# A change to a kernel

A Trainium2 kernel in raw Bass. Each change is traced through the code before it is run; then its result is given, and at the end why.

## The inputs

From the reference program:

~~~python
kernel_name = 'mk_xattn_ffn_d2_seqx_r4_fc6c06'
~~~

The reference program's inputs, by name, type and shape:

~~~text
x: float32 [128, 128, 256]
ctx_1024: float32 [128, 128, 256]
mask_1x1xSxS2_ik1: int32 [1, 1, 128, 128]
L0_xattn_w_q: float32 [256, 256]
L0_xattn_b_q: float32 [256]
L0_xattn_w_k: float32 [256, 256]
L0_xattn_b_k: float32 [256]
L0_xattn_w_v: float32 [256, 256]
L0_xattn_b_v: float32 [256]
L0_xattn_w_o: float32 [256, 256]
L0_xattn_b_o: float32 [256]
L0_ffn_Wg: float32 [256, 8]
L0_ffn_bg: float32 [8]
L0_ffn_W1: float32 [8, 256, 1024]
L0_ffn_b1: float32 [8, 1024]
L0_ffn_W2: float32 [8, 1024, 256]
L0_ffn_b2: float32 [8, 256]
L1_xattn_Wv: float32 [16, 16]
L1_xattn_Wk: float32 [16, 16]
L1_xattn_Wq: float32 [16, 16]
L1_xattn_Wo: float32 [256, 256]
L1_xattn_bo: float32 [256]
L1_ffn_W_fc: float32 [1024, 256]
L1_ffn_W_proj: float32 [256, 1024]
~~~

## The kernel

This version passes the check below. Parts that the changes do not touch are left out, as marked.

~~~python
from contextlib import ExitStack
import numpy as np
import concourse.bass as bass
from concourse import mybir
F32 = mybir.dt.float32
F16 = mybir.dt.float16
BF16 = mybir.dt.bfloat16
I32 = mybir.dt.int32
U32 = mybir.dt.uint32
ALU = mybir.AluOpType
ACT = mybir.ActivationFunctionType
AX = mybir.AxisListType
P = 128
S = 128
D = 256
KB = D // P
HEADS = 16
DK = D // HEADS
PAIR = 2
QB = HEADS // 2
EXP = 8
HID = 1024
HB = HID // P
EPS = 1e-5
LN_X, CTX_X, W_X, QK_X, Y_X, H_X = 10, 6, 8, 6, 6, 6
PARTS = 3
CHUNKS = 4
# ... lines 28 to 33 stand in the diff
def p2(e):
    return float(2.0 ** e)
class Unit:
    def __init__(self, base, off):
        self.base, self.off = base, off
        self.slot, self.slot4 = off % 2, off % 4
        self.static = isinstance(base, int)
        self.no = base * LOOP + off
        self.turn = base * (LOOP // 2) + off // 2
    def back(self, lag):
        return Unit(self.base, self.off - lag)
    def of(self, buffers):
        return buffers[self.no % len(buffers)]
class Sig:
    def __init__(self, sem, per=1):
        self.sem, self.per = sem, per
    def wait(self, eng, unit, k=None):
        k = self.per if k is None else k
        v = unit.no * self.per + k
        if unit.static and v <= 0:
            return
        eng.wait_ge(self.sem, v)
class DmaSig:
    def __init__(self, sems, n=1):
        self.sems, self.n = sems, n
    def inc(self, dma, unit):
        dma.then_inc(self.sems[unit.slot], 16)
    def wait(self, eng, unit):
        if unit.static and unit.no < 0:
            return
# ... lines 64 to 74 stand in the diff
        self.at = {u[0]: i for i, u in enumerate(users)}
    def wait(self, eng, name, unit):
        n = self.at[name]
        step = unit.off + self.users[n][1]
        for m in range(n - 1, n - 1 - 8 * len(self.users), -1):
            _, lag, freed, k = self.users[m % len(self.users)]
            before = Unit(unit.base, step + m // len(self.users) - lag)
            if unit.static and not 0 <= before.off < self.count:
                continue
            freed.wait(eng, before, k)
            return
class Kit:
    def __init__(self, nc, ctx, stage, whole=None):
        self.nc, self.ctx, self.stage, self.whole, self.sems = nc, ctx, stage, whole or self, []
    def sb(self, name, shape, dt):
        return self.ctx.enter_context(self.nc.sbuf_tensor(f"{self.stage}_{name}", shape, dt))
    def ps(self, name, banks=1):
        return self.ctx.enter_context(self.nc.psum_tensor(f"{self.stage}_{name}", [P, 512 * banks], F32))
    def sem(self, name):
        self.whole.sems.append(self.nc.alloc_semaphore(name=f"{self.stage}_{name}"))
        return self.whole.sems[-1]
    def end_phase(self):
        self.nc.clear_and_free_semaphores(self.sems)
        self.nc.all_engine_barrier()
    def sig(self, name, per=1):
        return Sig(self.sem(name), per)
    def dsig(self, name, n=1):
        return DmaSig([self.sem(f"{name}_a"), self.sem(f"{name}_b")], n)
def three_passes(eng, out, l_hi, l_lo, r_hi, r_lo, start, stop):
    eng.matmul(out, l_hi, r_hi, start=start, stop=False)
    eng.matmul(out, l_hi, r_lo, start=False, stop=False)
    return eng.matmul(out, l_lo, r_hi, start=False, stop=stop)
# ... lines 107 to 141 left out
        out[name] = tuple(k.sb(f"{name}_{x}", [P, n_in // P, n_out], F16) for x in ("hi", "lo"))
# ... lines 143 to 147 left out
    bank = [kk.ps(f"prep_ps{i}") for i in range(2)]
    for name, w, tr in mats:
        r, n = w.shape
        hi, lo = out[name]
# ... lines 152 to 168 left out
    s_ld, s_t, s_hi, s_lo, s_row, s_clear = (kk.sem(f"prep_{x}") for x in ("ld", "t", "hi", "lo", "row", "clear"))
    def jobs():
        for n, (blocks, hi, lo) in enumerate(turned):
            yield bank[n % 2][:, 0:len(blocks) * P], hi, lo, n + 1
        for src, hi, lo in plain + biases:
            yield src, hi, lo, 0
    count = len(turned) + len(plain) + len(biases)
    def sync(sp):
        for to, src in loads:
            sp.dma_start(to, src).then_inc(s_ld, 16)
# ... lines 179 to 192 left out
    def tensor(pe):
        pe.wait_ge(c["s_ident"], c["ident_ready"])
        pe.wait_ge(s_ld, 16 * len(loads))
        for n, (blocks, hi, lo) in enumerate(turned):
            if n >= 2:
                pe.wait_ge(s_lo, n - 1)
            for j, x in enumerate(blocks):
                m = pe.transpose(bank[n % 2][:, j * P:(j + 1) * P], x, c["ident"][:, :])
            m.then_inc(s_t, 1)
    def scalar(act):
        act.wait_ge(s_ld, 16 * len(loads))
        for src, hi, lo, t in jobs():
            if t:
                act.wait_ge(s_t, t)
            act.activation(hi, src, ACT.Copy, scale=p2(W_X)).then_inc(s_hi, 1)
    def vector(v):
        v.wait_ge(s_ld, 16 * len(loads))
        for n, (src, hi, lo, t) in enumerate(jobs()):
            v.wait_ge(s_hi, n + 1)
            v.scalar_tensor_tensor(out=lo, in0=src, scalar=p2(W_X), in1=hi, op0=ALU.mult,
                                   op1=ALU.subtract).then_inc(s_lo, 1)
# ... lines 214 to 217 left out
    hi, lo = kk.sb("bv_hi", [P, KB, P], F16), kk.sb("bv_lo", [P, KB, P], F16)
    bank = kk.ps("bv_ps")
    s_ld, s_v, s_pe = (kk.sem(f"bv_{x}") for x in ("ld", "v", "pe"))
    def sync(sp):
        sp.dma_start(column[:, :, :], io["L0_xattn_b_v"].rearrange("o (b p) -> p b o", p=P),
                     allow_slow_non_contiguous=True).then_inc(s_ld, 16)
        sp.dma_start(given[:, :], io["L0_xattn_b_o"].to_broadcast([P, D])).then_inc(s_ld, 16)
    def tensor(pe):
        s_lo, count = ready
        pe.wait_ge(s_lo, count)
        pe.wait_ge(s_v, 3)
        for kb in range(KB):
            m = three_passes(pe, bank[:, 0:D], hi[:, kb, :], lo[:, kb, :], w["wo"][0][:, kb, :], w["wo"][1][:, kb, :],
                             kb == 0, kb == KB - 1)
        m.then_inc(s_pe, 1)
# ... lines 233 to 244 left out
class Norm:
    def __init__(self, k, name, c, ticks_v, ticks_g, valid, products=2):
# ... lines 247 to 250 left out
        self.st = [k.sb(f"{name}_st{i}", [P, PAIR, 6], F32) for i in range(2)]
# ... lines 252 to 294 left out
    def apply_act(self, act, u, x):
        s = u.slot
        self.s_nb.wait(act, u)
        for a in range(PAIR):
            act.activation(self.xn[s][:, a, :], x[:, a, :], ACT.Identity, bias=self.nb[s][:, a:a + 1],
                           scale=self.rs[s][:, a:a + 1]).then_inc(self.s_xn.sem, 1)
    def split_rows(self, g, u, to, s_high, done):
# ... lines 302 to 307 left out
        g.tensor_tensor(to[:, :, 1, :], self.xn[s][:, :, :], to[:, :, 0, :], ALU.subtract).then_inc(done.sem, 1)
    def apply(self, g, u, x):
# ... lines 310 to 312 left out
        for a in range(PAIR):
            g.tensor_scalar(self.xn[s][:, a, :], x[:, a, :], self.mv[s][:, a, 0:1],
                            self.rs[s][:, a:a + 1], ALU.subtract, ALU.mult).then_inc(self.s_xn.sem, 1)
def transpose_pair(pe, bank, x, ident):
    for kb in range(KB):
        for a in range(PAIR):
            at = (kb * PAIR + a) * P
            m = pe.transpose(bank[:, at:at + P], x[:, a, kb * P:(kb + 1) * P], ident)
# ... lines 321 to 323 left out
def rows_out(sp, dst, rows):
    return sp.dma_start(dst.rearrange("(a s) n -> s a n", a=PAIR), rows.rearrange("p a w d -> p a (w d)"))
def columns_in(sp, to, src):
# ... lines 327 to 333 stand in the diff
    NX = 10
    HB2 = 2 * CH
    exp_scale = p2(-2 * QK_X) * (DK ** -0.5 if first else D ** -0.5)
    x_in, x_out, h_out = (io["x"], io["x1"], io["h"]) if first else (io["x2"], io["x3"], io["h3"])
    with ExitStack() as ctx:
        k = Kit(nc, ctx, f"{k0.stage}_loop", k0.whole)
        two = lambda name, shape, dt: [k.sb(f"{name}{i}", shape, dt) for i in range(2)]
        four = lambda name, shape, dt: [k.sb(f"{name}{i}", shape, dt) for i in range(4)]
# ... lines 342 to 349 stand in the diff
        mx = two("mx", [P, PAIR, HEADS], F32)
        nm = two("nm", [P, PAIR, HEADS], F32)
        m3 = two("m3", [P, PAIR, P], F16)
        mT = two("mT", [P, PAIR, S], F16)
        pt = (two if first else four)("pt", [P, HB2, S], F32)
        cut_by = () if first else CUT_BY_MIN + CUT_BY_PRODUCT
# ... lines 356 to 364 left out
        ring3 = [k.ps(f"ring{i}") for i in range(3)]
        score_bank = k.ps("score", 2)
        score_t_bank = k.ps("scoreT", 2)
        av_bank = k.ps("av")
# ... lines 369 to 373 left out
        d_x, d_c, d_xt = k.dsig("d_x"), k.dsig("d_c"), k.dsig("d_xt")
        d_q, d_k, d_x1, d_h = k.dsig("d_q"), k.dsig("d_k"), k.dsig("d_x1"), k.dsig("d_h")
        d_m, d_mp = k.dsig("d_m"), k.dsig("d_mp", 2)
        d_stq, d_stk = k.dsig("d_stq", 6), k.dsig("d_stk", 6 if first else 2)
        d_ct = k.dsig("d_ct")
        g = lambda name, per=1: k.sig(name, per)
        s_tx, s_tc, s_xh, s_xl, s_ch, s_cl = g("s_tx"), g("s_tc"), g("s_xh"), g("s_xl"), g("s_ch"), g("s_cl")
        s_q, s_k, s_v, s_qh, s_ql, s_kh, s_kl, s_ve = (g(n) for n in "s_q s_k s_v s_qh s_ql s_kh s_kl s_vev".split())
        s_s, s_mx, s_st, s_e, s_av = (g(n, NP) for n in "s_s s_mx s_st s_e s_av".split())
        s_ye, s_yt, s_rec, s_yn = (g(n, PAIR) for n in "s_ye s_yt s_rec s_yn".split())
# ... lines 384 to 387 left out
        s_late = k.sem("s_late")
        if first:
            plan = [(3, "t_x"), (8, "t_y"), (3, "q"), (7, "y0"), (2, "t_c"), (3, "k"), (5, "t_max"), (3, "v"),
                    (7, "y1"), (8, "o")]
            shared = (("t_x", "y0", "y1"), ("t_y", "t_c", "t_max", "v"), ("q", "k", "o"))
        else:
            plan = [(8, "t_y"), (4, "t_max"), (1, "q"), (7, "y1"), (6, "y0"), (8, "o")]
            shared = ((), ("t_max", "q", "o"), ("t_y", "y1", "y0"))
        read = {"y0": (s_yn, 1), "y1": (s_yn, 2), "t_y": (s_yl, 1), "o": (s_x1, 1), "t_max": (s_mte, 1),
                "t_x": (s_xl, 1), "q": (s_ql, 1), "k": (s_kl, 1), "v": (s_ve, 1),
                "t_c": (s_cl, 1)}
        ring, bank_of = {}, {}
        for i, products in enumerate(shared):
# ... lines 401 to 406 stand in the diff
        def cut(eng, n):
            with_min = n in CUT_BY_MIN
            def go(u):
                if with_min:
                    s_e.wait(eng, u, n + 1)
                else:
                    s_x[n].wait(eng, u)
                keep, op = (w["keep_min"], ALU.min) if with_min else (w["keep"], ALU.mult)
                p_n = pt[n][:, :, :]
                eng.tensor_tensor(p_n, p_n, keep[:, :].unsqueeze(1).to_broadcast([P, HB2, S]), op).then_inc(s_cut[n].sem, 1)
# ... lines 417 to 422 left out
        with nc.Block() as block:
            @block.sync
            def _(sp):
                def load_x(u):
                    ln0.s_xn.wait(sp, u.back(2))
                    s_x1.wait(sp, u.back(NX))
                    d_x.inc(sp.dma_start(u.of(xin)[:, :, :], xv[u.no]), u)
                def load_xT(u):
                    s_q.wait(sp, u.back(2))
# ... lines 432 to 483 left out
                def stack_k(u):
                    if u.static and u.no < len(kS):
                        sp.wait_ge(s_fill, len(m3) + 2 * (u.no + 1))
# ... lines 487 to 501 left out
                def place_max(u):
                    d_m.wait(sp, u)
                    for hh in range(2):
                        src = md[u.slot].rearrange("(i h b) n -> h i b n", i=PARTS, h=2)[hh]
                        at = 64 * hh + 3 * DK
                        d_mp.inc(sp.dma_start(qS[u.slot4][at:at + PARTS, :, :], src), u)
                if first:
                    tasks = [(5, place_max), (3, stack_k), (2, store_q), (9, store_x1), (0, load_x), (4, store_ct),
                             (4, store_max), (9, store_h), (0, load_c), (2, store_k), (2, stack_q)]
# ... lines 511 to 525 stand in the diff
                    p.memset(t, value).then_inc(s_fill, 1)
                    p.wait_ge(s_fill, n)
                for n, t in enumerate(m3):
                    fill(t[:, :, :], 0.0, n + 1)
                def fill_k(i):
                    for n, at in enumerate((32, 96), len(m3) + 2 * i + 1):
# ... lines 532 to 535 left out
                def maxima(u):
                    s = u.slot
                    s_mx.wait(p, u)
# ... lines 539 to 542 left out
                    def then(ins):
                        n[0] += 1
                        ins.then_inc(s_m3.sem, 1)
                        if n[0] < s_m3.per:
                            s_m3.wait(p, u, n[0])
                            settle(p, ticks_g)
# ... lines 549 to 554 left out
                def ctx_as_v(u):
                    d_c.wait(p, u)
                    s_av.wait(p, u.back(4))
# ... lines 558 to 567 left out
                def bias_x(u):
# ... lines 569 to 571 left out
                    p.tensor_tensor(x, x, w["bo_b"][:, :].unsqueeze(1).to_broadcast([P, PAIR, D]),
                                    ALU.add).then_inc(s_xb.sem, 1)
# ... lines 574 to 576 left out
                def rows1(u):
                    d_h.wait(p, u.back(2))
                    ln1.split_rows(p, u, hr[u.slot], s_hrh, s_hr)
                if first:
# ... lines 581 to 587 stand in the diff
                def free(name, u):
                    bank_of[name].wait(pe, name, u)
                def t_x(u):
# ... lines 591 to 654 left out
                    def go(u):
                        s_mx.wait(pe, u, n)
                        for hh in range(2):
                            pe.matmul(score_bank[:, hh * 512:(hh + 1) * 512], c["identb"][:, :], w["mask"][:, :], start=True,
                                      stop=False, skip_group_check=True)
# ... lines 660 to 683 left out
                    def go(u):
                        s_e.wait(pe, u, n)
                        for hh in range(2):
                            pe.matmul(score_t_bank[:, hh * 512:(hh + 1) * 512], c["identb"][:, :], w["maskT"][:, :],
                                      start=True, stop=False, skip_group_check=True)
# ... lines 689 to 710 left out
                def y_rows(a):
                    def go(u):
                        s_ye.wait(pe, u, a + 1)
                        free(f"y{a}", u)
                        for ch in range(CHUNKS):
                            at = slice(ch * P, (ch + 1) * P)
                            m = pe.transpose(ring[f"y{a}"][:, at], yE[u.slot][:, a, at], ident)
                        m.then_inc(s_yt.sem, 1)
# ... lines 719 to 729 left out
                if first:
                    tasks = [(3, make["t_x"]), (8, make["t_y"]), (7, av(2)), (5, score(3)), (7, score_t(3)),
# ... lines 732 to 735 left out
                else:
                    tasks = [(6, av(0)), (3, score(0)), (8, make["t_y"]), (5, mask_score_t(0)), (4, make["t_max"]),
                             (5, score_t(0)), (3, mask_score(1)), (6, av(1)), (3, score(1)), (5, score_t(1)),
# ... lines 739 to 745 stand in the diff
                    def go(u):
                        after.wait(act, u)
                        for f, ago in freed:
                            f.wait(act, u.back(ago))
                        act.activation(slot_of(dst, u)[:, 0, :, :], v4(src), ACT.Copy, scale=scale).then_inc(done.sem, 1)
# ... lines 751 to 754 left out
                def hi_q(u):
                    s_q.wait(act, u)
                    d_q.wait(act, u.back(2))
                    act.activation(qk[u.slot][:, 0, :, :], v4(ring["q"][:, :]), ACT.Copy,
                                   scale=p2(QK_X - LN_X - W_X)).then_inc(s_qh.sem, 1)
                def hi_k(u):
                    s_k.wait(act, u)
                    d_k.wait(act, u.back(2))
                    act.activation(qk[u.slot][:, 2, :, :], v4(ring["k"][:, :]), ACT.Copy,
                                   scale=p2(QK_X - CTX_X - W_X)).then_inc(s_kh.sem, 1)
                def copy_v(u):
                    s_v.wait(act, u)
                    s_av.wait(act, u.back(4))
                    act.activation(vx[u.slot4][:, :, :, 0:DK],
                                   ring["v"][:, :].rearrange("p (a h d) -> p a h d", a=PAIR, d=DK), ACT.Copy,
                                   scale=p2(-CTX_X - W_X)).then_inc(s_ve.sem, 1)
# ... lines 771 to 775 left out
                def expo(n):
                    def go(u):
                        s_st.wait(act, u, n + 1)
                        s_av.wait(act, u, n + 1 - len(pt))
                        if n in cut_by and n in CUT_BY_PRODUCT:
                            act.activation(pt[n][:, :, :], score_t_bank[:, :].rearrange("p (j n) -> p j n", j=HB2),
                                           ACT.Relu, scale=-exp_scale).then_inc(s_e.sem, 1)
                            return
                        act.activation(pt[n % len(pt)][:, :, :], score_t_bank[:, :].rearrange("p (j n) -> p j n", j=HB2),
                                       ACT.Exp, scale=exp_scale).then_inc(s_e.sem, 1)
                    return go
                def expo_under(n):
                    def go(u):
                        s_e.wait(act, u, n + 1)
                        act.activation(pt[n][:, :, :], pt[n][:, :, :], ACT.Exp, scale=-1.0).then_inc(s_x[n].sem, 1)
                    return go
                def copy_y(a):
                    def go(u):
                        s_av.wait(act, u, 2 * (a + 1))
                        s_yt.wait(act, u.back(2), a + 1)
                        act.activation(yE[u.slot][:, a, :], av_bank[:, :], ACT.Copy).then_inc(s_ye.sem, 1)
                    return go
# ... lines 798 to 800 left out
                if first:
                    tasks = [(5, copy_y(0)), (1, hi_x), (6, hi_y), (5, expo(3)), (1, hi_q), (0, hi_c), (5, copy_y(1)),
                             (4, expo(0)), (3, copy_max), (1, hi_k), (4, expo(1)), (4, expo(2)), (1, copy_v),
                             (7, norm1)]
# ... lines 805 to 811 stand in the diff
                    v.memset(t[:, :, :, DK:2 * DK], 1.0).then_inc(s_ones, 1)
                def lo_part(done, src, dst, w0, after, freed, scale):
                    def go(u):
                        after.wait(v, u)
                        for f, ago in freed:
                            f.wait(v, u.back(ago))
                        v.scalar_tensor_tensor(out=slot_of(dst, u)[:, w0 + 1, :, :], in0=v4(src), scalar=scale,
                                               in1=slot_of(dst, u)[:, w0, :, :], op0=ALU.mult,
                                               op1=ALU.subtract).then_inc(done.sem, 1)
# ... lines 821 to 826 left out
                def norm0_stats(u):
                    d_x.wait(v, u)
                    ln0.stats(v, u, u.of(xin))
                def add_x(u):
# ... lines 831 to 833 left out
                    else:
                        d_x.wait(v, u)
                    d_x1.wait(v, u.back(2))
# ... lines 837 to 844 left out
                def row_max(n):
                    a, g4 = n // 2, n % 2
                    def go(u):
                        s_s.wait(v, u, n + 1)
                        if n == 0:
                            s_m3.wait(v, u.back(2))
                        to = mx[u.slot][:, a, :].rearrange("p (h g j) -> p h g j", h=2, g=2)[:, :, g4, :]
                        v.tensor_reduce(to, score_bank[:, :].rearrange("p (h j n) -> p h j n", h=2, j=CH), AX.X,
                                        ALU.max).then_inc(s_mx.sem, 1)
                    return go
                def norm_y(a):
                    def go(u):
# ... lines 857 to 862 left out
                        v.tensor_tensor(yn[u.slot][:, a, :].rearrange("p (b hh d) -> p hh b d", hh=2, d=DK),
                                        y[:, :, 0:DK].rearrange("p (hh b) d -> p hh b d", hh=2),
                                        r.to_broadcast([P, 2, QB, DK]), ALU.mult).then_inc(s_yn.sem, 1)
                    return go
                if first:
                    tasks = [(7, norm_y(0)), (3, lo_k), (4, row_max(0)), (7, norm_y(1)), (4, row_max(1)), (8, add_x),
                             (4, row_max(2)), (2, lo_x), (4, row_max(3)), (7, lo_y), (2, lo_q), (1, norm0_stats),
                             (1, lo_c), (8, norm1_stats)]
                else:
# ... lines 872 to 878 stand in the diff
        out = bank[:, a * EXP:(a + 1) * EXP]
        at = slice(a * S, (a + 1) * S)
        for kb in range(KB):
            three_passes(pe, out, hT[:, 0, kb, at], hT[:, 1, kb, at], hi[:, kb, :], lo[:, kb, :], kb == 0, False)
        m = pe.matmul(out, c["ones10"][:, 0:S], w["bg"][:, :], start=False, stop=True)
    return m
def late_views(region):
    part = [region[:, i * HID:(i + 1) * HID].bitcast(F16) for i in range(4)]
    wf = tuple(t.rearrange("p (b n) -> p b n", b=KB) for t in part[0:2])
    wp = tuple(t.rearrange("p (b n) -> p b n", b=HB) for t in part[2:4])
    return {"wf": wf, "wp": wp}
def late_pieces(io):
    pieces = []
    for name, to in (("L1_ffn_W_fc", "wfr"), ("L1_ffn_W_proj", "wpr")):
        rows, cols = io[name].shape
# ... lines 894 to 924 left out
    more = [kk.sb(f"expert_raw{i}", [P, HID], F32) for i in range(4)]
# ... lines 926 to 933 left out
    bank = kk.ps("b1_ps")
    s_ld = s_first + [kk.sem(f"expert_ld{i}") for i in range(len(more))]
    s_hi, s_lo, s_b, s_t, s_i = (kk.sem(f"expert_{x}") for x in ("hi", "lo", "b", "t", "i"))
# ... lines 937 to 951 left out
    def tensor(pe):
        pe.wait_ge(s_h, 16)
        gate_products(pe, gate_bank, late, c, h0).then_inc(s_gp, 1)
        pe.wait_ge(s_b, 16)
        pe.transpose(bank[:, 0:EXP * HB], b1r[:, :], c["ident"][0:EXP * HB, 0:EXP * HB]).then_inc(s_t, 1)
# ... lines 957 to 960 left out
    def low(v, some):
        for i in some:
            hi, lo = jobs[i]
            v.wait_ge(s_hi, i + 1)
            v.scalar_tensor_tensor(out=lo, in0=view(i), scalar=p2(W_X), in1=hi, op0=ALU.mult,
                                   op1=ALU.subtract).then_inc(s_lo, 1)
# ... lines 967 to 978 left out
        idx, units = w["idx"], listed.shape[1]
# ... lines 980 to 986 left out
    at = idx[0:1, bass.ds(row, 1), cols].rearrange("p o n -> p (o n)")
    _, values = nc.values_load_multi_w_load_instructions(at, engines=[eng.engine], min_val=0, max_val=EXP - 1,
                                                         skip_runtime_bounds_check_because="VectorE has clamped them")
    return values
def experts(nc, k0, c, w, late, io, n_seq, spare):
    units = n_seq // PAIR
    NC = PAIR * 2 * 2
    with ExitStack() as ctx:
        k = Kit(nc, ctx, f"{k0.stage}_loop", k0.whole)
        two = lambda name, shape, dt: [k.sb(f"{name}{i}", shape, dt) for i in range(2)]
        hT = two("moe_h", [P, 2, KB, PAIR * S], F16)
# ... lines 998 to 1010 left out
        NB = 3
        hid_bank = [k.ps(f"hid{i}") for i in range(NB)]
        def hid(u, n):
            return hid_bank[(u.no * NC + n) % NB]
        y_bank = [[k.ps(f"moe_y{a}{ex}") for ex in range(2)] for a in range(PAIR)]
# ... lines 1016 to 1020 left out
        d_h, d_x, d_o, d_xr = k.dsig("m_h"), k.dsig("m_x"), k.dsig("m_o"), k.dsig("m_xr")
# ... lines 1022 to 1024 left out
        s_m1, s_ge, s_hi, s_lo, s_m2 = (k.sig(f"m_{n}", NC) for n in "m1 ge hi lo m2".split())
# ... lines 1026 to 1037 left out
                def load(u):
                    s_m1.wait(sp, u.back(2))
                    d_h.inc(columns_in(sp, hT[u.slot][:, :, :, :], io["h"][u.no]), u)
                    if u.no == 0:
                        sp.dma_start(w["b2"], io["L0_ffn_b2"].rearrange("(o e) d -> o (e d)", o=1).to_broadcast([P, EXP * D])
                                     ).then_inc(s_b2, 16)
                    s_x2.wait(sp, u.back(2))
                    d_x.inc(sp.dma_start(x1[u.slot][:, :, :], x1v[u.no]), u)
# ... lines 1046 to 1058 left out
                def store(u):
                    s_xb.wait(sp, u)
                    d_o.inc(sp.dma_start(x2v[u.no], x2[u.slot][:, :, :]), u)
# ... lines 1062 to 1301 left out
    def scalar(act):
        act.wait_ge(s_pe, 1)
        act.activation(w["wa"][0][:, 0, :], b1[:, 0:P], ACT.Copy, scale=p2(W_X)).then_inc(s_a, 1)
        act.wait_ge(s_pe, 3)
        act.activation(w["wo"][0][:, :, :], v4(b3[:, :]), ACT.Copy, scale=p2(W_X)).then_inc(s_a, 1)
# ... lines 1307 to 1332 left out
F_X = 4
STEPS, BETA, FIRE = 5, 0.9, 1.0
# ... lines 1335 to 1337 left out
    for _ in range(STEPS):
# ... lines 1339 to 1342 left out
def spike_steps():
    least = []
    for n in range(1, STEPS + 1):
        lo, hi = 0, int(np.array(4.0 * FIRE, np.float32).view(np.uint32))
        while hi - lo > 1:
            mid = (lo + hi) // 2
            if spikes_of(np.array(mid, np.uint32).view(np.float32)) >= n:
                hi = mid
            else:
# ... lines 1352 to 1509 stand in the diff
        for name in ("x1", "x2", "x3"):
            io[name] = nc.dram_tensor(f"{name}_scratch", (n_seq, S, D), F32, kind="Internal").ap()
        for name in ("h", "xn", "h3"):
            io[name] = nc.dram_tensor(f"{name}_scratch", (n_seq // PAIR, PAIR * S, 2 * D), F16, kind="Internal").ap()
        io["ks"] = nc.dram_tensor("ks_scratch", (n_seq // PAIR, 2, 3 * DK, QB, PAIR * S), F16, kind="Internal").ap()
        io["wfr"] = nc.dram_tensor("wfr_scratch", (2, HID, D), F16, kind="Internal").ap()
# ... lines 1516 to 1522 left out
        w_late = late_views(region)
# ... lines 1524 to 1527 left out
        with ExitStack() as c1:
# ... lines 1529 to 1536 left out
            with ExitStack() as tmp:
                kk = Kit(nc, tmp, "prep1", k1)
                split, clear_rows, place_rows, ready = prepare_weights(kk, c, w, mats, biases)
# ... lines 1540 to 1543 left out
        with ExitStack() as c2:
# ... lines 1545 to 1547 left out
            with ExitStack() as tmp:
                kk = Kit(nc, tmp, "prep2", k2)
                most, rest = prepare_experts(kk, c, w, w_late, io, idx_d, first_raw, s_first)
                together(nc, most, prepare_shared_heads(kk, c, w_late, io), rest)
            experts(nc, k2, c, w, w_late, io, n_seq, region[:, 4 * HID:AHEAD * HID])
# ... lines 1553 to 1563 stand in the diff
    import concourse.bacc as _bacc
    from concourse.bass_utils import run_bass_kernel_spmd as _run
    nc = _bacc.Bacc("TRN2", target_bir_lowering=False, num_devices=1)
    arrays, io = {}, {}
    short = {"ctx_1024": "ctx", "mask_1x1xSxS2_ik1": "mask"}
# ... lines 1569 to 1574 left out
        io[key] = nc.dram_tensor(f"in_{key}", a.shape, mybir.dt.from_np(a.dtype), kind="ExternalInput").ap()
    n_seq = io["x"].shape[0]
# ... lines 1577 to 1580 left out
~~~

## The check

Each version is built for the chip and then run in the instruction-level simulator with its race detector on. The run must end, and the outputs must be finite and agree with the reference within bounds. A version can fail by a data race, a semaphore race, a deadlock, NaN or inf, wrong values, a read of memory that it has not written, or a refusal by the build. The simulator fills memory that was never written with NaN and refuses most reads of bytes that still belong to an earlier tile. The race detector takes semaphore waits and drains, with what follows from them, as order. Queue order serves between TensorE's matmuls and transposes, except in the row-tile case below; on another engine it does not order a compute instruction's write after an earlier compute instruction's read, whatever the distance. It also counts as data races, when nothing orders them, two engines on one PSUM bank and 32-partition quadrant, reads included; two matmuls from different row tiles of one tiling mode into one bank and quadrant; and two Pool instructions in which different Q7 cores both read or both write the same 16 partitions, the cores being counted from each operand's start partition. A wait on an engine's compute instruction covers its earlier compute instructions. Most reads of SBUF or PSUM bytes last written under another tensor's name are refused, padding included.

## Change 1, to the kernel above

~~~diff
--- before.py
+++ after.py
@@ -28,6 +28,7 @@
 CH = 4
 M_X = 15
 AHEAD = 9
+NEXT_DEPTH, NEXT_START = 3, dict(zip(("sync", "tensor", "scalar", "gpsimd", "vector"), (5, 5, 5, 5, 6)))
 KEPT = 3e38
 LOOP = 4
 CUT_BY_MIN, CUT_BY_PRODUCT = (1,), (3,)
@@ -64,11 +65,18 @@
         eng.wait_ge(self.sems[unit.slot], (unit.turn + 1) * (16 * self.n))
 def settle(eng, ticks):
     eng.sem_inc(ticks, 1)
-def run_steps(eng, tasks, count, depth):
-    for s in range(count + depth):
+def run_steps(eng, tasks, count, depth, then=None, then_depth=0, start=0):
+    def step(tasks, s):
         for lag, task in tasks:
             if 0 <= s - lag < count:
                 task(Unit(0, s - lag))
+    for s in range(count + depth):
+        step(tasks, s)
+        if then and s >= count + start:
+            step(then, s - count - start)
+    if then:
+        for s in range(depth - start, count + then_depth):
+            step(then, s)
 class Bank:
     def __init__(self, users, count):
         self.users, self.count = users, count
@@ -327,7 +335,7 @@
     return sp.dma_start(to.rearrange("p w b n -> p (w b) n"), src, transpose=True)
 def v4(t):
     return t.rearrange("p (b n) -> p b n", b=KB)
-def attention(nc, k0, c, w, io, n_seq, first, raw_ahead=()):
+def attention(nc, k0, c, w, io, n_seq, first, raw_ahead=(), then=None):
     units = n_seq // PAIR
     NP = 4
     DEPTH = 12
@@ -342,8 +350,8 @@
         xin = [k.sb(f"xin{i}", [P, PAIR, D], F32) for i in range(NX if first else 2)]
         cin = two("cin", [P, PAIR, D], F32)
         xT = two("xT", [P, 2, KB, PAIR * S], F16)
-        cT = four("cT", [P, 2, KB, PAIR * S], F16)
-        qk = two("qk", [P, 4, KB, PAIR * S], F16)
+        cT = first and four("cT", [P, 2, KB, PAIR * S], F16)
+        qk = two("qk", [P, 4 if first else 2, KB, PAIR * S], F16)
         qS = four("qS", [P, QB, PAIR * S], F16)
         kS = four("kS", [P, QB, PAIR * S], F16)
         vx = four("vx", [P, PAIR, HEADS, 2 * DK], F32)
@@ -401,6 +409,12 @@
             bank = Bank([(name, lag, *read[name]) for lag, name in plan if name in products], units)
             for name in products:
                 ring[name], bank_of[name] = ring3[i], bank
+        def half_banks(bank):
+            return [bank[:, 0:512], bank[:, 512:1024]]
+        more = then and then(k, half_banks(score_bank) + half_banks(score_t_bank), [ring3[0], av_bank], pt, {
+            "scores": s_mx, "weights": s_e, "products": s_av, "sums": s_ye, "h": d_h, "x": d_x1, "late": s_late})
+        def follow(engine, eng):
+            return more and dict(then=more[engine](eng), then_depth=NEXT_DEPTH, start=NEXT_START[engine]) or {}
         def heads(n):
             a, g4 = n // 2, n % 2
             return a, slice(a * S, (a + 1) * S), [4 * g4 + j for j in range(CH)]
@@ -511,15 +525,17 @@
                 else:
                     tasks = [(5, load_c), (1, load_xT), (5, store_max), (3, stack_q), (11, store_x1), (12, store_h),
                              (2, store_q), (8, load_r), (5, place_max), (2, stack_k)]
-                run_steps(sp, tasks + [(0, ahead)], units, DEPTH)
+                run_steps(sp, tasks + [(0, ahead)], units, DEPTH, **follow("sync", sp))
                 if not first:
                     sp.wait_ge(s_late, 64)
+                if more:
+                    more["sync_end"](sp)
                 for s in range(2):
-                    last = Unit(0, units - 2 + s)
-                    d_x1.wait(sp, last)
-                    d_h.wait(sp, last)
+                    end = Unit(0, units - 2 + s)
+                    d_x1.wait(sp, end)
+                    d_h.wait(sp, end)
                     if first:
-                        d_ct.wait(sp, last)
+                        d_ct.wait(sp, end)
             @block.gpsimd
             def _(p):
                 def fill(t, value, n):
@@ -581,7 +597,7 @@
                     tasks = [(6, bias_x), (8, maxima), (5, norm0), (12, rstd1), (12, rows1)]
                 else:
                     tasks = [(11, rows1), (4, maxima), (5, ctx_as_v), (6, cut(p, 3)), (9, rstd1)]
-                run_steps(p, tasks, units, DEPTH)
+                run_steps(p, tasks, units, DEPTH, **follow("gpsimd", p))
             @block.tensor
             def _(pe):
                 ident = c["ident"][:, :]
@@ -739,7 +755,7 @@
                              (1, make["q"]), (7, make["y1"]), (3, mask_score(2)), (5, mask_score_t(2)), (3, score(2)),
                              (6, av(2)), (5, score_t(2)), (6, av(3)), (3, mask_score(3)), (6, make["y0"]),
                              (3, score(3)), (5, score_t(3)), (8, make["o"]), (2, mask_score(0))]
-                run_steps(pe, tasks, units, DEPTH)
+                run_steps(pe, tasks, units, DEPTH, **follow("tensor", pe))
             @block.scalar
             def _(act):
                 def hi_part(done, src, dst, after, freed, scale):
@@ -805,7 +821,7 @@
                 else:
                     tasks = [(5, copy_max), (6, expo(0)), (6, expo(1)), (2, hi_q), (7, copy_y(0)), (6, expo(2)),
                              (7, copy_y(1)), (10, norm1), (6, expo(3)), (6, expo_under(3)), (8, hi_y)]
-                run_steps(act, tasks, units, DEPTH)
+                run_steps(act, tasks, units, DEPTH, **follow("scalar", act))
             @block.vector
             def _(v):
                 for t in vx:
@@ -872,7 +888,7 @@
                     tasks = [(8, norm_y(0)), (10, add_x), (4, row_max(0)), (10, norm1_stats), (9, lo_y),
                              (4, row_max(1)), (8, norm_y(1)), (2, lo_q), (4, row_max(2)), (6, cut(v, 1)),
                              (4, row_max(3))]
-                run_steps(v, tasks, units, DEPTH)
+                run_steps(v, tasks, units, DEPTH, **follow("vector", v))
 def gate_products(pe, bank, w, c, hT):
     hi, lo = w["wg"]
     for a in range(PAIR):
@@ -1352,158 +1368,164 @@
                 lo = mid
         least.append(float(np.array(hi, np.uint32).view(np.float32)))
     return least
-def spiking(nc, k0, c, w, io, n_seq):
+def spiking(k, w, io, n_seq, hid_bank, y_bank, spare, before):
     units = n_seq // PAIR
     NC = HB // 2
     at_least = spike_steps()
-    with ExitStack() as ctx:
-        k = Kit(nc, ctx, f"{k0.stage}_loop", k0.whole)
-        two = lambda name, shape, dt: [k.sb(f"{name}{i}", shape, dt) for i in range(2)]
-        hT = two("sp_h", [P, 2, KB, PAIR * S], F16)
-        x3 = two("sp_x3", [P, PAIR, D], F32)
-        out = two("sp_out", [P, PAIR, D], F32)
-        y = two("sp_y", [P, PAIR, D], F32)
-        cnt = [k.sb(f"sp_cnt{i}", [P, PAIR, D], F32) for i in range(2)]
-        r = [k.sb(f"sp_r{i}", [P, 2, PAIR * S], F32) for i in range(4)]
-        q = [k.sb(f"sp_q{i}", [P, 2, PAIR * S], F32) for i in range(4)]
-        fh = [k.sb(f"sp_fh{i}", [P, 2, PAIR * S], F16) for i in range(4)]
-        fl = [k.sb(f"sp_fl{i}", [P, 2, PAIR * S], F16) for i in range(4)]
-        hid_bank = [k.ps(f"sp_hid{i}") for i in range(4)]
-        y_bank = [k.ps(f"sp_yb{i}") for i in range(2)]
-        d_h, d_x, d_o = k.dsig("p_h"), k.dsig("p_x"), k.dsig("p_o")
-        s_m1, s_r, s_q, s_hi, s_m2 = (k.sig(f"p_{n}", NC) for n in "m1 r q hi m2".split())
-        V_LOW = NC // 2
-        s_lov, s_log = k.sig("p_lov", V_LOW), k.sig("p_log", NC - V_LOW)
-        s_y, s_out = k.sig("p_y"), k.sig("p_out")
-        s_sp = k.sig("p_sp", STEPS)
-        x3v = io["x3"].rearrange("(u a) s d -> u s a d", a=PAIR)
-        outv = io["out"].rearrange("(u a) s d -> u s a d", a=PAIR)
-        def wait_low(eng, u, n):
-            if n < V_LOW:
-                s_lov.wait(eng, u, n + 1)
-            else:
-                s_log.wait(eng, u, n - V_LOW + 1)
-        def low_part(eng, u, n):
-            s_hi.wait(eng, u, n + 1)
-            s_q.wait(eng, u, n + 1)
-            done = s_lov if n < V_LOW else s_log
-            eng.tensor_tensor(fl[n][:, :, :], q[n][:, :, :], fh[n][:, :, :], ALU.subtract).then_inc(done.sem, 1)
-        with nc.Block() as block:
-            @block.sync
-            def _(sp):
-                def load(u):
-                    s_m1.wait(sp, u.back(2))
-                    d_h.inc(columns_in(sp, hT[u.slot][:, :, :, :], io["h3"][u.no]), u)
-                def load_x(u):
-                    s_out.wait(sp, u.back(2))
-                    d_x.inc(sp.dma_start(x3[u.slot][:, :, :], x3v[u.no]), u)
-                def store(u):
-                    s_out.wait(sp, u)
-                    d_o.inc(sp.dma_start(outv[u.no], out[u.slot][:, :, :]), u)
-                run_steps(sp, [(0, load), (1, load_x), (2, store)], units, 3)
-                for s in range(2):
-                    d_o.wait(sp, Unit(0, units - 2 + s))
-            @block.tensor
-            def _(pe):
-                def up(n):
-                    def go(u):
-                        if n == 0:
-                            d_h.wait(pe, u)
-                        s_r.wait(pe, u, n - 3)
-                        hi, lo = w["wf"]
-                        for j in range(2):
-                            cols = slice((2 * n + j) * P, (2 * n + j + 1) * P)
-                            for kb in range(KB):
-                                m = three_passes(pe, hid_bank[n % 4][:, j * 256:(j + 1) * 256], hi[:, kb, cols], lo[:, kb, cols],
-                                                 hT[u.slot][:, 0, kb, :], hT[u.slot][:, 1, kb, :], kb == 0, kb == KB - 1)
-                        m.then_inc(s_m1.sem, 1)
-                    return go
-                def down(n):
-                    def go(u):
-                        wait_low(pe, u, n)
-                        if n == 0:
-                            s_y.wait(pe, u.back(2))
-                        hi, lo = w["wp"]
-                        for j in range(2):
-                            for a in range(PAIR):
-                                o = y_bank[u.slot][:, a * D:(a + 1) * D]
-                                at = slice(a * S, (a + 1) * S)
-                                hb = 2 * n + j
-                                st, sto = hb == 0 and a == 0, hb == HB - 1 and a == PAIR - 1
-                                for i, (l, rr) in enumerate(((fh, hi), (fh, lo), (fl, hi))):
-                                    m = pe.matmul(o, l[n % 4][:, j, at], rr[:, hb, :], start=st and i == 0,
-                                                  stop=sto and i == 2, skip_group_check=True)
-                        m.then_inc(s_m2.sem, 1)
-                    return go
-                tasks = []
-                for n in range(NC):
-                    tasks.append((1, up(n)))
-                    tasks.append((1, down(n - 2)) if n >= 2 else (2, down(n + NC - 2)))
-                run_steps(pe, tasks, units, 3)
-            @block.scalar
-            def _(act):
-                def relu(n):
-                    def go(u):
-                        s_m1.wait(act, u, n + 1)
-                        s_q.wait(act, u.back(1), n + 1)
-                        act.activation(r[n][:, :, :], v4(hid_bank[n][:, :]), ACT.Relu,
-                                       scale=p2(F_X // 2 - LN_X - W_X)).then_inc(s_r.sem, 1)
-                    return go
-                def square(n):
-                    def go(u):
-                        s_r.wait(act, u, n + 1)
-                        s_m2.wait(act, u.back(1), n + 1)
-                        act.activation(fh[n][:, :, :], r[n][:, :, :], ACT.Square).then_inc(s_hi.sem, 1)
-                    return go
-                def copy_y(u):
-                    s_m2.wait(act, u)
-                    s_out.wait(act, u.back(2))
-                    act.activation(y[u.slot][:, :, :], y_bank[u.slot][:, :].rearrange("p (a n) -> p a n", a=PAIR), ACT.Copy,
-                                   scale=p2(-F_X - W_X)).then_inc(s_y.sem, 1)
-                tasks = []
-                for n in range(NC):
-                    tasks += [(1, relu(n)), (1, square(n))]
-                    if n == 1:
-                        tasks.append((2, copy_y))
-                run_steps(act, tasks, units, 3)
-            @block.gpsimd
-            def _(g):
-                def sq(n):
-                    def go(u):
-                        s_r.wait(g, u, n + 1)
-                        wait_low(g, u.back(1), n)
-                        g.tensor_tensor(q[n][:, :, :], r[n][:, :, :], r[n][:, :, :], ALU.mult).then_inc(s_q.sem, 1)
-                    return go
-                def low(n):
-                    return lambda u: low_part(g, u, n)
-                tasks = []
-                for n in range(NC):
-                    tasks += [(1, sq(n))] + ([(1, low(n))] if n >= V_LOW else [])
-                run_steps(g, tasks, units, 3)
-            @block.vector
-            def _(v):
-                def count(n):
-                    def go(u):
-                        yy = y[u.slot][:, :, :]
-                        if n == 0:
-                            s_y.wait(v, u)
-                            s_out.wait(v, u.back(1))
-                            v.tensor_scalar(cnt[0][:, :, :], yy, at_least[0], None, ALU.is_ge).then_inc(s_sp.sem, 1)
-                            return
-                        s_sp.wait(v, u, n)
-                        v.scalar_tensor_tensor(out=cnt[n % 2][:, :, :], in0=yy, scalar=at_least[n],
-                                               in1=cnt[(n - 1) % 2][:, :, :], op0=ALU.is_ge,
-                                               op1=ALU.add).then_inc(s_sp.sem, 1)
-                    return go
-                def add_spikes(u):
-                    d_x.wait(v, u)
-                    d_o.wait(v, u.back(2))
-                    s_sp.wait(v, u)
-                    v.scalar_tensor_tensor(out=out[u.slot][:, :, :], in0=cnt[(STEPS - 1) % 2][:, :, :], scalar=1.0 / STEPS,
-                                           in1=x3[u.slot][:, :, :], op0=ALU.mult, op1=ALU.add).then_inc(s_out.sem, 1)
-                def low(n):
-                    return lambda u: low_part(v, u, n)
-                run_steps(v, [(1, low(0)), (1, low(1))] + [(2, count(n)) for n in range(STEPS)] + [(2, add_spikes)], units, 3)
+    ended = Unit(0, units - 1)
+    two = lambda name, shape, dt: [k.sb(f"{name}{i}", shape, dt) for i in range(2)]
+    hT = two("sp_h", [P, 2, KB, PAIR * S], F16)
+    x3 = two("sp_x3", [P, PAIR, D], F32)
+    out = two("sp_out", [P, PAIR, D], F32)
+    y = two("sp_y", [P, PAIR, D], F32)
+    cnt = [k.sb(f"sp_cnt{i}", [P, PAIR, D], F32) for i in range(2)]
+    r, q = ([t[:, at:at + CH, :].rearrange("p (b j) s -> p b (j s)", b=2) for t in spare] for at in (0, CH))
+    fh = [k.sb(f"sp_fh{i}", [P, 2, PAIR * S], F16) for i in range(4)]
+    fl = [k.sb(f"sp_fl{i}", [P, 2, PAIR * S], F16) for i in range(4)]
+    d_h, d_x, d_o = k.dsig("p_h"), k.dsig("p_x"), k.dsig("p_o")
+    s_m1, s_r, s_q, s_hi, s_m2 = (k.sig(f"p_{n}", NC) for n in "m1 r q hi m2".split())
+    V_LOW = NC // 2
+    s_lov, s_log = k.sig("p_lov", V_LOW), k.sig("p_log", NC - V_LOW)
+    s_y, s_out = k.sig("p_y"), k.sig("p_out")
+    s_sp = k.sig("p_sp", STEPS)
+    x3v = io["x3"].rearrange("(u a) s d -> u s a d", a=PAIR)
+    outv = io["out"].rearrange("(u a) s d -> u s a d", a=PAIR)
+    def wait_low(eng, u, n):
+        if n < V_LOW:
+            s_lov.wait(eng, u, n + 1)
+        else:
+            s_log.wait(eng, u, n - V_LOW + 1)
+    def low_part(eng, u, n):
+        s_hi.wait(eng, u, n + 1)
+        s_q.wait(eng, u, n + 1)
+        done = s_lov if n < V_LOW else s_log
+        eng.tensor_tensor(fl[n][:, :, :], q[n][:, :, :], fh[n][:, :, :], ALU.subtract).then_inc(done.sem, 1)
+    def sync(sp):
+        def load(u):
+            s_m1.wait(sp, u.back(2))
+            if u.no >= units - 2:
+                before["h"].wait(sp, u)
+            d_h.inc(columns_in(sp, hT[u.slot][:, :, :, :], io["h3"][u.no]), u)
+        def load_x(u):
+            s_out.wait(sp, u.back(2))
+            if u.no >= units - 2:
+                before["x"].wait(sp, u)
+            d_x.inc(sp.dma_start(x3[u.slot][:, :, :], x3v[u.no]), u)
+        def store(u):
+            s_out.wait(sp, u)
+            d_o.inc(sp.dma_start(outv[u.no], out[u.slot][:, :, :]), u)
+        return [(0, load), (1, load_x), (2, store)]
+    def sync_end(sp):
+        for s in range(2):
+            d_o.wait(sp, Unit(0, units - 2 + s))
+    def tensor(pe):
+        def up(n):
+            def go(u):
+                if n == 0:
+                    d_h.wait(pe, u)
+                    if u.no == 0:
+                        pe.wait_ge(before["late"], 64)
+                if u.no == 0:
+                    before["scores" if n < 2 else "weights"].wait(pe, ended)
+                s_r.wait(pe, u, n - 3)
+                hi, lo = w["wf"]
+                for j in range(2):
+                    cols = slice((2 * n + j) * P, (2 * n + j + 1) * P)
+                    for kb in range(KB):
+                        m = three_passes(pe, hid_bank[n % 4][:, j * 256:(j + 1) * 256], hi[:, kb, cols], lo[:, kb, cols],
+                                         hT[u.slot][:, 0, kb, :], hT[u.slot][:, 1, kb, :], kb == 0, kb == KB - 1)
+                m.then_inc(s_m1.sem, 1)
+            return go
+        def down(n):
+            def go(u):
+                wait_low(pe, u, n)
+                if n == 0:
+                    s_y.wait(pe, u.back(2))
+                    if u.no == 1:
+                        before["sums"].wait(pe, ended)
+                hi, lo = w["wp"]
+                for j in range(2):
+                    for a in range(PAIR):
+                        o = y_bank[u.slot][:, a * D:(a + 1) * D]
+                        at = slice(a * S, (a + 1) * S)
+                        hb = 2 * n + j
+                        st, sto = hb == 0 and a == 0, hb == HB - 1 and a == PAIR - 1
+                        for i, (l, rr) in enumerate(((fh, hi), (fh, lo), (fl, hi))):
+                            m = pe.matmul(o, l[n % 4][:, j, at], rr[:, hb, :], start=st and i == 0,
+                                          stop=sto and i == 2, skip_group_check=True)
+                m.then_inc(s_m2.sem, 1)
+            return go
+        tasks = []
+        for n in range(NC):
+            tasks.append((1, up(n)))
+            tasks.append((1, down(n - 2)) if n >= 2 else (2, down(n + NC - 2)))
+        return tasks
+    def scalar(act):
+        def relu(n):
+            def go(u):
+                s_m1.wait(act, u, n + 1)
+                if u.no == 0:
+                    before["products"].wait(act, ended)
+                s_q.wait(act, u.back(1), n + 1)
+                act.activation(r[n][:, :, :], v4(hid_bank[n]), ACT.Relu,
+                               scale=p2(F_X // 2 - LN_X - W_X)).then_inc(s_r.sem, 1)
+            return go
+        def square(n):
+            def go(u):
+                s_r.wait(act, u, n + 1)
+                s_m2.wait(act, u.back(1), n + 1)
+                act.activation(fh[n][:, :, :], r[n][:, :, :], ACT.Square).then_inc(s_hi.sem, 1)
+            return go
+        def copy_y(u):
+            s_m2.wait(act, u)
+            s_out.wait(act, u.back(2))
+            act.activation(y[u.slot][:, :, :], y_bank[u.slot][:, :].rearrange("p (a n) -> p a n", a=PAIR), ACT.Copy,
+                           scale=p2(-F_X - W_X)).then_inc(s_y.sem, 1)
+        tasks = []
+        for n in range(NC):
+            tasks += [(1, relu(n)), (1, square(n))]
+            if n == 1:
+                tasks.append((2, copy_y))
+        return tasks
+    def gpsimd(g):
+        def sq(n):
+            def go(u):
+                s_r.wait(g, u, n + 1)
+                if u.no == 0:
+                    before["products"].wait(g, ended)
+                wait_low(g, u.back(1), n)
+                g.tensor_tensor(q[n][:, :, :], r[n][:, :, :], r[n][:, :, :], ALU.mult).then_inc(s_q.sem, 1)
+            return go
+        def low(n):
+            return lambda u: low_part(g, u, n)
+        tasks = []
+        for n in range(NC):
+            tasks += [(1, sq(n))] + ([(1, low(n))] if n >= V_LOW else [])
+        return tasks
+    def vector(v):
+        def count(n):
+            def go(u):
+                yy = y[u.slot][:, :, :]
+                if n == 0:
+                    s_y.wait(v, u)
+                    s_out.wait(v, u.back(1))
+                    v.tensor_scalar(cnt[0][:, :, :], yy, at_least[0], None, ALU.is_ge).then_inc(s_sp.sem, 1)
+                    return
+                s_sp.wait(v, u, n)
+                v.scalar_tensor_tensor(out=cnt[n % 2][:, :, :], in0=yy, scalar=at_least[n],
+                                       in1=cnt[(n - 1) % 2][:, :, :], op0=ALU.is_ge,
+                                       op1=ALU.add).then_inc(s_sp.sem, 1)
+            return go
+        def add_spikes(u):
+            d_x.wait(v, u)
+            d_o.wait(v, u.back(2))
+            s_sp.wait(v, u)
+            v.scalar_tensor_tensor(out=out[u.slot][:, :, :], in0=cnt[(STEPS - 1) % 2][:, :, :], scalar=1.0 / STEPS,
+                                   in1=x3[u.slot][:, :, :], op0=ALU.mult, op1=ALU.add).then_inc(s_out.sem, 1)
+        def low(n):
+            return lambda u: low_part(v, u, n)
+        return [(1, low(0)), (1, low(1))] + [(2, count(n)) for n in range(STEPS)] + [(2, add_spikes)]
+    return {"sync": sync, "sync_end": sync_end, "tensor": tensor, "scalar": scalar, "gpsimd": gpsimd, "vector": vector}
 def build(nc, io, n_seq=128):
     with ExitStack() as ctx:
         k = Kit(nc, ctx, "all")
@@ -1553,11 +1575,7 @@
             k2.end_phase()
         with ExitStack() as c3:
             k3 = Kit(nc, c3, "phase3")
-            attention(nc, k3, c, w_late, io, n_seq, False)
-            k3.end_phase()
-        with ExitStack() as c4:
-            k4 = Kit(nc, c4, "phase4")
-            spiking(nc, k4, c, w_late, io, n_seq)
+            attention(nc, k3, c, w_late, io, n_seq, False, then=lambda k, *shared: spiking(k, w_late, io, n_seq, *shared))
 _ROWS = ("L0_xattn_b_q", "L0_xattn_b_k", "L0_xattn_b_v", "L0_xattn_b_o", "L0_ffn_bg", "L1_xattn_bo")
 def kernel(**inputs):
     import numpy as _np
~~~

### Trace

1. The hunks, in order.
- `NEXT_DEPTH, NEXT_START` are new: 3, and 5 for every engine except vector, which has 6.
- `run_steps` can interleave a second task list.
- `attention` gains `then`.
- `cT` exists only when `first`. `qk` shrinks from 4 to 2 planes otherwise.
- `half_banks`, `more` and `follow` are added. They hand over score_bank, score_t_bank, ring3[0], av_bank, pt and seven signals.
- The sync tail gains `sync_end`, and `last` becomes `end`.
- The five `run_steps` calls take `follow`.
- `spiking` becomes a set of task lists with `before` waits. r and q become views of `pt`, and hid_bank and y_bank become borrowed banks.
- `build` drops phase 4 and both the `end_phase` of phase 3 and its barrier.

2. `run_steps` indices. `n_seq` is taken as the default 128, so units = 64 and depth = 12. With start 5, the main loop gives second-list steps 0 to 6 at s = 69 to 75, and the tail runs `range(7, 67)`. With start 6 it gives 0 to 5, and the tail is `range(6, 67)`. No step is skipped or doubled. With largest lag 2, unit 63 runs at step 65, inside 66. In phase 1 `more` is None, `follow` yields `{}`, and the behaviour is unchanged.

3. Names and shapes. `then(k, 4 halves, 2 banks, pt, dict)` matches `spiking(k, w, io, n_seq, hid_bank, y_bank, spare, before)`. `s_mx, s_e, s_av, s_ye, d_h, d_x1, s_late` are all made above the call. pt[i] is [128, 8, 128] F32 and there are four when not first. `t[:, 0:4, :]` becomes [128, 2, 256], the old shape of r, and 4:8 gives q. The halves do not overlap. A half bank is 512 fp32, one bank; `v4` gives [128, 2, 256].

4. Does r overwrite pt while attention still uses it? `relu` for unit 0 waits `before["products"].wait(act, ended)`, that is s_av ≥ 63·4+4 = 256, so every av product has read its weights. The cuts and `expo_under` on pt precede those products. `sq` on GpSimd has the same wait before q is written. Later units follow by s_q, s_r and the low signals as before. The views carry pt's own name, so the bytes are not foreign.

5. PSUM. `up(0)` and `up(1)` write the two score halves after s_mx ≥ 256, all row maxima read. `up(2)` and `up(3)` write the scoreT halves after s_e ≥ 256, all exponentials read; the Relu branch of `expo` also increments s_e. Those reads follow the score matmuls, so the row-tile matter between PE writes is closed too. For y, slot 0 is ring3[0], and `shared` begins with `()` in phase 3, so no product uses that bank. Slot 1 is av_bank; `down(0)` of unit 1 waits s_ye ≥ 63·2+2 = 128, the last `copy_y`. Total banks are 3+2+2+1 = 8.

6. Weights. wf and wp arrive by DMAs counted on s_late. The barrier used to follow `sp.wait_ge(s_late, 64)`; now `up(0)` of unit 0 has `pe.wait_ge(before["late"], 64)`, and `down` comes later on PE behind it. The same full count of 64 is used, so no partial count is taken as complete. `ahead` is issued at lag 0, so all of it is queued by s = 63.

7. DRAM h3: `load(v)` waits on d_h only for v ≥ 62. What orders h3[0]? `rows1(u)` begins with `d_h.wait(p, u.back(2))` and signals s_hr, on which the store of h must rest (that line is left out). Sync step 69+v has issued `store_h` of unit 57+v, so stores to 55+v have landed: for v = 0 through unit 55, for v = 6 through 61, and it stays 61 to v = 61. Units 62 and 63 have the explicit waits. Each value is exact per slot, 16·(turn+1).

8. DRAM x3: `add_x(u)` has `d_x1.wait(v, u.back(2))`, and `store_x1(u)` follows add_x. `load_x(v)` is at s = 70+v, where unit 59+v has been issued, so 57+v has landed; the limit 61 is reached at v = 4. Units 62 and 63 wait explicitly. Closed.

9. Deadlock, the risk of interleaving. PE at s = 70 runs attention with `y1(63)` and `o(62)`, then up0, up1, up2, down0(0), up3.
- `o(62)` needs `lo_y(62)`, vector lag 9, s = 71. Those vector tasks stand before the second list's step 1, also s = 71, because vector starts at 6.
- Vector s = 71 tasks need `y1(63)`, ahead of `o` in PE's list; add_x(61) needs o(61), PE s = 69, and d_x1(59), stored at sync s = 70, whose second-list loads of units 1 and 0 do not block.
- down0(0) needs low(0), vector s = 71, which needs square(0) and sq(0) at s = 70 on scalar and GpSimd. GpSimd reaches sq after rstd1(61), which needs vector's stats at s = 71, before low. It closes.

10. Next trip, s = 71. `o(63)` needs lo_y(63) at vector s = 72; vector first clears low(0), low(1) of unit 0 and its s = 72 attention tasks. hi_y(63) at scalar s = 71 stands before relu of unit 1. Sync's store(0) at s = 71 waits s_out of unit 0, vector s = 72 second list; vector's attention part there needs sync's s = 71 tasks, which are listed first. copy_y(0) needs down3(0), which PE issues before up2 of unit 1, as before the change.

11. Last attention work. rstd1(63) on GpSimd at s = 72 needs stats at vector s = 73; add_x(63) there needs d_x1(61), sync s = 72 tasks, behind sync's s = 71 store(0), satisfied at vector s = 72. rows1(63) at GpSimd s = 74 needs norm1(63), scalar s = 73, and d_h(61), sync s = 73, behind store(1), which is vector s = 73's second list and needs GpSimd only through s = 72. No cycle.

12. Shrunk tensors. `cT` being False fails only if phase 3 indexes it; the printed phase 3 tasks list no t_c, hi_c, lo_c or store_ct, and the plan has no `t_c`. qk planes 2 and 3 are written by `hi_k` and `lo_k`, neither in phase 3 lists; `hi_q` uses plane 0 and `lo_q` the next. Bodies of stack_k and the score operands are left out.

13. Space. New per partition: h, x3, out, y, cnt, fh, fl, 4 KiB each, 28 KiB; saved: cT 8 KiB and qk 4 KiB. Growth is 16 KiB over phase 3. The total cannot be formed, since many tensors are left out. Semaphores grow by about 16 in one phase; total also unseen.

14. Tail. `sync_end` waits d_o for units 62 and 63, so outputs have landed. Dropping `end_phase` leaves no later user of those semaphores. All transposing loads printed here are issued by sync, one stream, which the Trainium skill requires of transposes in flight together.

15. Weighing. No ordering fault appears. Riskiest new access is relu's write into pt while attention drains, closed by `before["products"].wait(act, ended)`; next is the unwaited h3 load, closed through rows1's d_h wait. Remaining doubt is SBUF space and the unseen uses of cT. The forecast is a pass.

Verdict before the run: it passes the check (chance of passing: 83 in 100).

### Result

The version passed the check. It also gave the right result on a Trainium2 chip.

## Why change 1 passed

A near version deadlocked:

~~~text
DeadlockException: Deadlock detected!
simulate(): machine quiescent with 13 timeline(s) still parked — deadlock:
  Core 0: DVE waits for ACT, ACT waits for PE, PE waits for DVE.
  Core 0: DVE is stuck at I-148481 (EventSemaphore, just before kernel.py:1402): phase3_loop_p_hi (Sem194) is 0 and must be >= 1. ACT I-144130 (Activation, kernel.py:1477) would add 1, but comes 4 instructions after I-144124, where ACT is stuck; 255 more instructions would add to it.
[cut]
~~~

From that version to this one:

~~~diff
--- before.py
+++ after.py
@@ -29,5 +29,5 @@
 M_X = 15
 AHEAD = 9
-NEXT_START, NEXT_DEPTH = 5, 3
+NEXT_DEPTH, NEXT_START = 3, dict(zip(("sync", "tensor", "scalar", "gpsimd", "vector"), (5, 5, 5, 5, 6)))
 KEPT = 3e38
 LOOP = 4
@@ -415,5 +415,5 @@
             "scores": s_mx, "weights": s_e, "products": s_av, "sums": s_ye, "h": d_h, "x": d_x1, "late": s_late})
         def follow(engine, eng):
-            return more and dict(then=more[engine](eng), then_depth=NEXT_DEPTH, start=NEXT_START) or {}
+            return more and dict(then=more[engine](eng), then_depth=NEXT_DEPTH, start=NEXT_START[engine]) or {}
         def heads(n):
             a, g4 = n // 2, n % 2
~~~

The tightest place is vector's turn into the second list. Every engine runs its list in program order, so a parked wait blocks all that stands behind it. At s = 70 tensor's `(8, make["o"])` is `o(62)`, ahead of `up(0)` of unit 0, and `o(62)` needs `lo_y(62)`. `y1(63)`, earlier in tensor's list, waits for `lo_y(62)` too: `free` holds it until `t_y(62)` has been read out of the bank they share. Vector's `(9, lo_y)` reaches unit 62 only at s = 71.

In the near version, `NEXT_START, NEXT_DEPTH = 5, 3` put `low(0)` of unit 0 at the end of vector's s = 70. That waits on `square(0)`, then `relu(0)`, then `up(0)`, which stands behind `o(62)`. The message shows the loop: DVE waits for ACT, ACT for PE, PE for DVE. Sem `p_hi` is 0 and must reach 1, and 1 + 255 = 256 = 64·4 increments fits unit 0, n = 0. ACT's parked instruction is `relu(0)` or, more likely, `hi_y(62)`, which stands just ahead of it at scalar's s = 70 and needs `t_y(62)`. The bank of `t_y(62)` is free only after `norm_y(0)` of unit 63, vector's s = 71. The message as cut does not name the task.

With `(5, 5, 5, 5, 6)` read through `NEXT_START[engine]`, vector's second-list step 1 falls at s = 71, after `lo_y(62)` there. The rule comes from the code's list order, and the message confirms the cycle.

The trace in hindsight. The forecast was right. Step 9 decided it, and named "because vector starts at 6" as the reason, which is the line that differs from the near version. Its task list "then up0, up1, up2, down0(0), up3" is incomplete: at second-list step 1 tensor also issues `down(1)` of unit 0 after `up(3)`. It waits on `low(1)` at vector's s = 71 and leaves the finding unchanged. The step also passes over the bank waits of `t_y(62)` and `y1(63)` on vector's s = 71; they are met by attention tasks that stand before `low(0)` there.

The other recounted figures hold: 16 KiB growth, 16 semaphores, 8 banks, thresholds 256 and 128, and the d_h and d_x1 ranges.

Steps 6, 7, 8 and 12 leaned on unprinted bodies (`ahead`, `store_h`, `store_x1`, `lo_q`, the score operands), and step 13 could form no total. The pass settles these doubts for the simulator, and the reported chip run gave the right result.

To carry over. When a second task list is interleaved after the first on several in-order engines, compute for each engine the step at which each of the new list's cross-engine waits stands. Check that no earlier-list task that the awaited work needs, directly or through other engines, lies behind it.
